# A change to a kernel

A Trainium2 kernel in Tile. Each change is traced through the code before it is run; then its result is given, and at the end why.

## The inputs

From the reference program:

~~~python
kernel_name = 'mk_seq_postln_d1_jaxref_r4_9f0d09'
~~~

The reference program's inputs, by name, type and shape:

~~~text
L0_attn_query: float32 [16, 512, 256]
L0_attn_wq: float32 [256, 256]
L0_attn_wk: float32 [256, 256]
L0_attn_wv: float32 [256, 256]
L0_attn_wo: float32 [256, 256]
L0_attn_Aq: float32 [256, 8]
L0_attn_Bq: float32 [8, 256]
L0_attn_Av: float32 [256, 8]
L0_attn_Bv: float32 [8, 256]
L0_ffn_W_exp: float32 [256, 1024]
L0_ffn_b_exp: float32 [1024]
L0_ffn_up_weights: float32 [10, 512, 2, 2]
L0_ffn_up_bias: float32 [1024]
L0_ffn_down_weights: float32 [10, 512, 2, 2]
L0_ffn_W_con: float32 [1024, 256]
L0_ffn_b_con: float32 [256]
L0_ffn_down_bias: float32 [256]
~~~

## The kernel

This version passes the check below.

~~~python
from collections import deque
from contextlib import ExitStack
import numpy as np
import concourse.bass as bass
import concourse.tile as tile
from concourse import mybir
from concourse.masks import make_identity
from concourse._compat import with_exitstack
F32 = mybir.dt.float32
BF16 = mybir.dt.bfloat16
AF = mybir.ActivationFunctionType
ALU = mybir.AluOpType
PSUM = bass.MemoryType.PSUM
P = 128
NH = 16
DH = 16
HG = 32
NG = P // HG
NS = 10
NSP = 7
LN_EPS = 1e-5
MASKED = -float(2**30)
HUGE = 3.0e38
LORA_SCALE = 32.0 / 8.0
QK_SCALE = 1.0 / DH**0.5
BEHIND = 3
@with_exitstack
def decoder_layer(
    ctx: ExitStack,
    tc: tile.TileContext,
    x: bass.AP,
    xT: bass.AP,
    wq: bass.AP,
    wk: bass.AP,
    wv: bass.AP,
    wo: bass.AP,
    aqT: bass.AP,
    bq: bass.AP,
    avT: bass.AP,
    bv: bass.AP,
    wexpT: bass.AP,
    coef_up: bass.AP,
    coef_dn: bass.AP,
    up_bias: bass.AP,
    wcon: bass.AP,
    b_con: bass.AP,
    down_bias: bass.AP,
    rope: bass.AP,
    perms: bass.AP,
    out: bass.AP,
):
    nc = tc.nc
    B, T, D = x.shape
    NT = T // P
    NC = D // P
    DHID = wcon.shape[0]
    NHC = DHID // P
    DA = D + 1
    NQ = NC * 2
    const = ctx.enter_context(tc.tile_pool(name="const", bufs=1))
    small = ctx.enter_context(tc.tile_pool(name="small", bufs=2))
    ring2 = ctx.enter_context(tc.tile_pool(name="ring2", bufs=2))
    zpool = ctx.enter_context(tc.tile_pool(name="z", bufs=3))
    ppool = ctx.enter_context(tc.tile_pool(name="probs", bufs=2))
    hpool = ctx.enter_context(tc.tile_pool(name="hid", bufs=1))
    ps_w = ctx.enter_context(tc.tile_pool(name="ps_w", bufs=3, space=PSUM))
    ps_a = ctx.enter_context(tc.tile_pool(name="ps_a", bufs=1, space=PSUM))
    ps_b = ctx.enter_context(tc.tile_pool(name="ps_b", bufs=1, space=PSUM))
    ps_pv = ctx.enter_context(tc.tile_pool(name="ps_pv", bufs=1, space=PSUM))
    def bank(name, shape):
        return ps_w.tile(shape, F32, tag="w", name=name)
    wqk = const.tile([P, NC, 2 * D], F32, name="wqk")
    wv_sb = const.tile([P, NC, D], F32, name="wv_sb")
    wo_sb = const.tile([P, NC, D], F32, name="wo_sb")
    rope_sb = const.tile([P, 2, T], F32, name="rope_sb")
    lora = const.tile([8, 4, D], F32, name="lora")
    for n, src in enumerate((aqT, bq, avT, bv)):
        nc.sync.dma_start(lora[:, n, :], src)
    nc.scalar.dma_start(wqk[:, :, 0:D], wq.rearrange("(c p) e -> p c e", p=P))
    nc.sync.dma_start(wqk[:, :, D : 2 * D], wk.rearrange("(c p) e -> p c e", p=P))
    xTs, zs = {}, {}
    def load_xT(b):
        xTs[b] = ring2.tile([P, NC, T], F32, tag="xT", name=f"xT_{b}")
        nc.sync.dma_start(xTs[b], xT[b].rearrange("(c p) t -> p c t", p=P))
    def load_x(b):
        zs[b] = zpool.tile([P, NT, D], F32, tag="z", name=f"z_{b}")
        nc.sync.dma_start(zs[b], x[b].rearrange("(t p) d -> p t d", p=P))
    load_xT(0)
    nc.scalar.dma_start(rope_sb, rope)
    nc.scalar.dma_start(wv_sb, wv.rearrange("(c p) e -> p c e", p=P))
    ya = hpool.tile([P, NHC, DA], F32, tag="h", name="ya")
    nc.scalar.dma_start(ya, wexpT.rearrange("(c p) d -> p c d", p=P))
    coefs = const.tile([P, 2, NS, NHC, 2], F32, name="coefs")
    nc.scalar.dma_start(coefs[:, 0], coef_up)
    nc.scalar.dma_start(coefs[:, 1], coef_dn)
    perm_sb = const.tile([P, NSP, P], F32, name="perm_sb")
    nc.scalar.dma_start(perm_sb, perms)
    ubias = const.tile([P, NHC], F32, name="ubias")
    nc.scalar.dma_start(ubias, up_bias)
    wdn = const.tile([P, NHC, D], F32, name="wdn")
    nc.scalar.dma_start(wdn, wcon.rearrange("(c p) d -> p c d", p=P))
    nc.scalar.dma_start(wo_sb, wo.rearrange("(c p) e -> p c e", p=P))
    bias2 = const.tile([P, 2, D], F32, name="bias2")
    nc.scalar.dma_start(bias2[:, 0, :], b_con.partition_broadcast(P))
    nc.scalar.dma_start(bias2[:, 1, :], down_bias.partition_broadcast(P))
    yb = const.tile([P, NHC, DA], F32, name="yb")
    wup = yb.rearrange("p c d -> p (c d)")[:, 0 : NC * DHID].rearrange(
        "p (c e) -> p c e", c=NC
    )
    hbias = const.tile([P, NHC], F32, name="hbias")
    ident = const.tile([P, P], F32, name="ident")
    make_identity(nc, ident)
    causal = const.tile([P, T], F32, name="causal")
    nc.gpsimd.memset(causal, 0.0)
    nc.gpsimd.affine_select(
        out=causal[:, T - P : T],
        in_=causal[:, T - P : T],
        pattern=[[-1, P]],
        compare_op=ALU.is_ge,
        fill=MASKED,
        base=0,
        channel_multiplier=1,
    )
    junk = const.tile([P, T], BF16, name="junk")
    ones_row = const.tile([NG, T], F32, name="ones_row")
    nc.gpsimd.memset(ones_row, 1.0)
    zero_row = const.tile([NG, T], F32, name="zero_row")
    nc.gpsimd.memset(zero_row, 0.0)
    power = const.tile([P, NT], F32, name="power")
    nc.gpsimd.memset(power, -0.5)
    for n, w_sb in ((0, wqk), (2, wv_sb)):
        for c in range(NC):
            pl = bank(f"pl_{n}_{c}", [P, D])
            nc.tensor.matmul(
                pl, lora[:, n, c * P : (c + 1) * P], lora[:, n + 1, :], start=True, stop=True
            )
            nc.vector.scalar_tensor_tensor(
                w_sb[:, c, 0:D], pl, LORA_SCALE, w_sb[:, c, 0:D], ALU.mult, ALU.add
            )
    nc.vector.tensor_scalar(wqk[:, :, 0:D], wqk[:, :, 0:D], QK_SCALE, None, ALU.mult)
    NR = 2
    qz, kz, vaugs, mxs = [], [], [], []
    for r in range(NR):
        qz.append([const.tile([P, 2, T], F32, name=f"qz{r}_{c}") for c in range(NC)])
        kz.append([const.tile([P, 2, T], F32, name=f"kz{r}_{c}") for c in range(NC)])
        for c in range(NC):
            nc.gpsimd.memset(qz[r][c][:, 1, :], 0.0)
            nc.gpsimd.memset(kz[r][c][:, 1, :], 0.0)
        vaug = const.tile([P, NT, NH, HG], F32, name=f"vaug{r}")
        nc.gpsimd.memset(vaug[:, :, :, DH:HG], 1.0)
        vaugs.append(vaug)
        mx = const.tile([P, NT, P], F32, name=f"mx{r}")
        nc.gpsimd.memset(mx, 0.0)
        mxs.append(mx)
    def slots(ap, first, count):
        return ap.rearrange("(g i) t -> g i t", i=HG)[:, first : first + count, :]
    for r in range(NR):
        for c in range(NC):
            nc.sync.dma_start(
                slots(kz[r][c][:, 1, :], 0, 1), ones_row.rearrange("g (o t) -> g o t", o=1)
            )
    def stage_matrix(side, s, c):
        off = small.tile([P, P], F32, tag="off", name=f"off_{side}_{s}_{c}")
        nc.gpsimd.tensor_scalar(
            off, perm_sb[:, s, :], coefs[:, side, s, c, 1:2], None, ALU.mult
        )
        m = small.tile([P, P], F32, tag="sm", name=f"sm_{side}_{s}_{c}")
        nc.vector.scalar_tensor_tensor(
            m, ident, coefs[:, side, s, c, 0:1], off, ALU.mult, ALU.add
        )
        return m
    def within_chunk(side, s, c, y, dst, cols):
        m = stage_matrix(side, s, c)
        pb = bank(f"pb_{side}_{s}_{c}", [P, cols])
        nc.tensor.matmul(pb, m, y[:, c, :], start=True, stop=True)
        nc.scalar.copy(dst[:, c, :], pb)
    def across_chunks(side, s, c, src, dst, cols):
        other = c ^ (1 << (s - NSP))
        t = small.tile([P, cols], F32, tag="cross", name=f"cross_{side}_{s}_{c}")
        nc.gpsimd.tensor_scalar(
            t, src[:, other, :], coefs[:, side, s, c, 1:2], None, ALU.mult
        )
        nc.vector.scalar_tensor_tensor(
            dst[:, c, :], src[:, c, :], coefs[:, side, s, c, 0:1], t, ALU.mult, ALU.add
        )
    def up_done(d):
        for half in range(2):
            pt = bank(f"ptw_{d}_{half}", [P, 4, P])
            for n in range(4):
                nc.tensor.transpose(
                    pt[:, n, :], ya[:, 4 * half + n, d * P : (d + 1) * P], ident
                )
            nc.vector.tensor_copy(
                wup[:, d, half * 4 * P : (half + 1) * 4 * P],
                pt.rearrange("p n q -> p (n q)"),
            )
    def fold_tasks():
        yd = ya[:, :, 0:D]
        for s in range(NSP):
            for c in range(NHC):
                dst = yb if s == NSP - 1 else ya
                yield lambda s=s, c=c, d=dst: within_chunk(0, s, c, ya, d, DA)
        for s in range(NSP, NS):
            src, dst = (yb, ya) if (s - NSP) % 2 == 0 else (ya, yb)
            for c in range(NHC):
                yield lambda s=s, c=c, a=src, d=dst: across_chunks(0, s, c, a, d, DA)
        yield lambda: nc.vector.tensor_add(
            hbias, ya[:, :, D : D + 1].rearrange("p c o -> p (c o)"), ubias
        )
        for d in range(NC):
            yield lambda d=d: up_done(d)
        for n, s in enumerate(range(NS - 1, NSP - 1, -1)):
            src, dst = (wdn, yd) if n % 2 == 0 else (yd, wdn)
            for c in range(NHC):
                yield lambda s=s, c=c, a=src, d=dst: across_chunks(1, s, c, a, d, D)
        for s in range(NSP - 1, -1, -1):
            src = yd if s == NSP - 1 else wdn
            for c in range(NHC):
                yield lambda s=s, c=c, a=src: within_chunk(1, s, c, a, wdn, D)
        yield lambda: nc.vector.tensor_add(bias2[:, 0, :], bias2[:, 0, :], bias2[:, 1, :])
    def project(b, side, c):
        pq = bank(f"pqk_{b}_{side}_{c}", [P, T])
        e = side * D + c * P
        for d in range(NC):
            nc.tensor.matmul(
                pq, wqk[:, d, e : e + P], xTs[b][:, d, :], start=(d == 0), stop=(d == NC - 1)
            )
        own = ring2.tile([P, T], F32, tag="own", name=f"own_{b}_{side}_{c}")
        nc.scalar.copy(own, pq)
        swap = ring2.tile([P, T], F32, tag="swap", name=f"swap_{b}_{side}_{c}")
        for e in range(2):
            nc.sync.dma_start(
                swap.rearrange("(i two) t -> i two t", two=2)[:, e, :],
                own.rearrange("(i two) t -> i two t", two=2)[:, 1 - e, :],
            )
        return own, swap
    def turn(b, side, c, own, swap):
        z = (qz, kz)[side][b % NR][c]
        nc.gpsimd.tensor_tensor(own, own, rope_sb[:, 0, :], ALU.mult)
        nc.gpsimd.tensor_tensor(swap, swap, rope_sb[:, 1, :], ALU.mult)
        nc.gpsimd.tensor_tensor(z[:, 0, :], own, swap, ALU.add)
        if side == 0:
            nc.sync.dma_start(z[:, 1, :], z[:, 0, :])
            nc.sync.dma_start(
                slots(z[:, 1, :], 0, 1), zero_row.rearrange("g (o t) -> g o t", o=1)
            )
        else:
            for g in range(NG):
                odd = slice(HG * g + DH, HG * (g + 1))
                nc.sync.dma_start(z[odd, 1, :], z[odd, 0, :])
            nc.sync.dma_start(
                slots(z[:, 0, :], DH, 1), ones_row.rearrange("g (o t) -> g o t", o=1)
            )
    def project_v(b, t):
        pv = bank(f"pvv_{b}_{t}", [P, D])
        for d in range(NC):
            nc.tensor.matmul(
                pv,
                xTs[b][:, d, t * P : (t + 1) * P],
                wv_sb[:, d, :],
                start=(d == 0),
                stop=(d == NC - 1),
            )
        nc.scalar.copy(vaugs[b % NR][:, t, :, 0:DH], pv.rearrange("p (h i) -> p h i", i=DH))
    def largest(b, c, par, t, pair):
        n = (t + 1) * P
        ps = ps_a.tile([P, 2, T], F32, tag="a", name=f"pm_{b}_{c}_{par}_{t}_{pair}")
        q, k = qz[b % NR][c], kz[b % NR][c]
        mms = []
        for i in range(2):
            g = 2 * pair + i
            rows = slice(HG * g, HG * g + (HG if par else DH))
            mms.append(
                lambda i=i, rows=rows: nc.tensor.matmul(
                    ps[:, i, 0:n],
                    q[rows, par, t * P : n],
                    k[rows, par, 0:n],
                    start=True,
                    stop=True,
                )
            )
        def after():
            for i in range(2):
                g = 2 * pair + i
                col = HG * g + (0 if par else DH)
                nc.vector.tensor_tensor_reduce(
                    out=junk[:, 0:n],
                    in0=ps[:, i, 0:n],
                    in1=causal[:, T - n : T],
                    scale=-1.0,
                    scalar=HUGE,
                    op0=ALU.add,
                    op1=ALU.min,
                    accum_out=mxs[c][:, t, col : col + 1],
                )
        return mms, after
    def place_largest(b, c):
        pt = bank(f"ptm_{b}_{c}", [P, NT, P])
        for t in range(NT):
            nc.tensor.transpose(pt[:, t, :], mxs[c][:, t, :], ident)
        mT = ring2.tile([P, T], F32, tag="mT", name=f"mT_{b}_{c}")
        nc.scalar.copy(mT, pt.rearrange("p t q -> p (t q)"))
        q = qz[b % NR][c]
        nc.sync.dma_start(slots(q[:, 0, :], DH, 1), slots(mT, DH, 1))
        nc.sync.dma_start(slots(q[:, 1, :], 0, 1), slots(mT, 0, 1))
    state = {}
    def weights(b, c, par, k, pair):
        n = T - k * P
        ps = ps_b.tile([P, 2, T], F32, tag="b", name=f"pe_{b}_{c}_{par}_{k}_{pair}")
        qt, kt = qz[b % NR][c], kz[b % NR][c]
        if pair == 0:
            state["pT"] = ppool.tile([P, NG, T], F32, tag="pT", name=f"pT_{b}_{c}_{par}_{k}")
        pT = state["pT"]
        mms = []
        for i in range(2):
            g = 2 * pair + i
            rows = slice(HG * g, HG * g + (HG if par else DH + 1))
            mms.append(
                lambda i=i, rows=rows: nc.tensor.matmul(
                    ps[:, i, 0:n],
                    kt[rows, par, k * P : (k + 1) * P],
                    qt[rows, par, k * P : T],
                    start=True,
                    stop=True,
                )
            )
        def after():
            nc.scalar.activation(
                pT[:, 2 * pair : 2 * pair + 2, 0:n], ps[:, :, 0:n], AF.Exp
            )
            nc.gpsimd.affine_select(
                out=pT[:, 2 * pair : 2 * pair + 2, 0:P],
                in_=pT[:, 2 * pair : 2 * pair + 2, 0:P],
                pattern=[[0, 2], [1, P]],
                compare_op=ALU.is_ge,
                fill=0.0,
                base=0,
                channel_multiplier=-1,
            )
        return mms, after, pT
    def weigh(b, c, par, k, pT):
        if k == 0:
            state["po"] = ps_pv.tile([P, T], F32, tag="pv", name=f"po_{b}_{c}_{par}")
        po = state["po"]
        n = T - k * P
        for g in range(NG):
            h = 2 * NG * c + 2 * g + par
            nc.tensor.matmul(
                po[HG * g : HG * (g + 1), k * P : T],
                vaugs[b % NR][:, k, h, :],
                pT[:, g, 0:n],
                start=(k == 0),
                stop=(k == NT - 1),
            )
        if k == NT - 1:
            normalize_heads(b, c, par, po)
    def normalize_heads(b, c, par, po):
        if (c, par) == (0, 0):
            state["o", b] = ring2.tile([P, NT, NH, DH], F32, tag="o", name=f"o_{b}", bufs=1)
        oT = ring2.tile([P, T], F32, tag="oT", name=f"oT_{b}_{c}_{par}")
        nc.scalar.copy(oT, po)
        state["back", b, c, par] = oT
    def turn_back(b, c, par):
        oT = state.pop(("back", b, c, par))
        pt = bank(f"pto_{b}_{c}_{par}", [P, NT, P])
        for t in range(NT):
            nc.tensor.transpose(pt[:, t, :], oT[:, t * P : (t + 1) * P], ident)
        heads = pt.rearrange("p t (g i) -> p t g i", i=HG)
        rec = small.tile([P, NT, NG, 1], F32, tag="rec", name=f"rec_{b}_{c}_{par}")
        nc.vector.reciprocal(rec, heads[:, :, :, DH : DH + 1])
        o = state["o", b].rearrange("p t (c g two) i -> p t c g two i", c=NC, two=2)
        nc.vector.tensor_tensor(
            o[:, :, c, :, par, :],
            heads[:, :, :, 0:DH],
            rec.to_broadcast([P, NT, NG, DH]),
            ALU.mult,
        )
    def project_out(b, t):
        of = state["o", b][:, t, :, :].rearrange("p h i -> p (h i)")
        pc = bank(f"ptc_{b}_{t}", [P, NC, P])
        for c in range(NC):
            nc.tensor.transpose(pc[:, c, :], of[:, c * P : (c + 1) * P], ident)
        ocT = small.tile([P, NC, P], F32, tag="ocT", name=f"ocT_{b}_{t}")
        nc.scalar.copy(ocT, pc)
        pw = bank(f"pwo_{b}_{t}", [P, D])
        for c in range(NC):
            nc.tensor.matmul(
                pw, ocT[:, c, :], wo_sb[:, c, :], start=(c == 0), stop=(c == NC - 1)
            )
        z = zs[b]
        nc.vector.tensor_add(z[:, t, :], pw, z[:, t, :])
        stats_of(1, b, t)
    def stats_of(which, b, t):
        if t == 0:
            state["stats", which, b] = small.tile(
                [P, NT, 2], F32, tag=f"stats{which}", name=f"stats{which}_{b}"
            )
        bn = small.tile([P, nc.vector.BN_STATS_DIM], F32, tag="bn", name=f"bn{which}_{b}_{t}")
        nc.vector.bn_stats(bn, zs[b][:, t, :])
        nc.vector.bn_aggr(state["stats", which, b][:, t, :], bn)
    def normalize(which, b):
        stats = state.pop(("stats", which, b))
        var = small.tile([P, NT], F32, tag="var", name=f"var{which}_{b}")
        nc.vector.tensor_scalar(var, stats[:, :, 1], LN_EPS, None, ALU.add)
        rstd = small.tile([P, NT], F32, tag="rstd", name=f"rstd{which}_{b}")
        nc.gpsimd.tensor_tensor(rstd, var, power, ALU.pow)
        for t in range(NT):
            nc.vector.tensor_scalar(
                zs[b][:, t, :],
                zs[b][:, t, :],
                stats[:, t, 0:1],
                rstd[:, t : t + 1],
                ALU.subtract,
                ALU.mult,
            )
    def turn_x1(b, c):
        if c == 0:
            state["x1T", b] = ring2.tile([P, NC, T], F32, tag="x1T", name=f"x1T_{b}", bufs=1)
        pt = bank(f"pt1_{b}_{c}", [P, NT, P])
        for t in range(NT):
            nc.tensor.transpose(pt[:, t, :], zs[b][:, t, c * P : (c + 1) * P], ident)
        nc.vector.tensor_copy(
            state["x1T", b][:, c, :], pt.rearrange("p t q -> p (t q)")
        )
        if c == NC - 1:
            nc.gpsimd.tensor_tensor(
                zs[b],
                zs[b],
                bias2[:, 0:1, :].to_broadcast([P, NT, D]),
                ALU.add,
            )
    def hidden(b, hc):
        if hc == 0:
            state["h", b] = hpool.tile([P, NHC, T], F32, tag="h", name=f"h_{b}")
        ph = bank(f"ph_{b}_{hc}", [P, T])
        for c in range(NC):
            nc.tensor.matmul(
                ph,
                wup[:, c, hc * P : (hc + 1) * P],
                state["x1T", b][:, c, :],
                start=(c == 0),
                stop=(c == NC - 1),
            )
        if hc % 2 == 0:
            nc.vector.tensor_copy(state["h", b][:, hc, :], ph)
        else:
            nc.scalar.copy(state["h", b][:, hc, :], ph)
    def gelus(b):
        h = state["h", b]
        for hc in range(NHC):
            nc.scalar.activation(
                h[:, hc, :], h[:, hc, :], AF.Gelu, bias=hbias[:, hc : hc + 1]
            )
    def contract(b, t, half):
        if half == 0:
            state["py"] = bank(f"py_{b}_{t}", [P, D])
        py = state["py"]
        for hc in range(half * NHC // 2, (half + 1) * NHC // 2):
            nc.tensor.matmul(
                py,
                state["h", b][:, hc, t * P : (t + 1) * P],
                wdn[:, hc, :],
                start=(hc == 0),
                stop=(hc == NHC - 1),
            )
        if half == 1:
            nc.vector.tensor_add(zs[b][:, t, :], py, zs[b][:, t, :])
            stats_of(2, b, t)
    def store(b):
        normalize(2, b)
        nc.sync.dma_start(out[b].rearrange("(t p) d -> p t d", p=P), zs[b])
    last = B * NQ + BEHIND + 12
    others = [[] for _ in range(last)]
    def add(s, f):
        others[max(s, 0)].append(f)
    def queue_project(b, side, c, s):
        def first(b=b, side=side, c=c):
            state["pr", b, side, c] = project(b, side, c)
        def second(b=b, side=side, c=c):
            turn(b, side, c, *state.pop(("pr", b, side, c)))
        add(s, first)
        add(s, second)
    for f in range(1):
        for side in range(2):
            for c in range(NC):
                own = project(0, side, c)
                turn(0, side, c, *own)
        for t in range(NT):
            project_v(0, t)
    fold = list(fold_tasks())
    for b in range(B):
        s = b * NQ
        if b + 1 < B:
            add(s, lambda b=b: load_xT(b + 1))
            for side in range(2):
                queue_project(b + 1, side, 0, s + 1)
            for side in range(2):
                queue_project(b + 1, side, 1, s + 3)
            for t in range(NT):
                add(s + 3, lambda b=b, t=t: project_v(b + 1, t))
        add(s + 2, lambda b=b: place_largest(b, 0))
        add(s + 3, lambda b=b: load_x(b))
        add(s + 4, lambda b=b: place_largest(b, 1))
        for n in range(NQ):
            add(s + BEHIND + n + 1, lambda b=b, n=n: turn_back(b, n // 2, n % 2))
        for t in range(NT):
            add(s + 7, lambda b=b, t=t: project_out(b, t))
        add(s + 7, lambda b=b: normalize(1, b))
        for c in range(NC):
            add(s + 8, lambda b=b, c=c: turn_x1(b, c))
        for hc in range(NHC):
            add(s + 8 if hc < 6 else s + 9, lambda b=b, hc=hc: hidden(b, hc))
        add(s + 9, lambda b=b: gelus(b))
        for t in range(NT):
            for half in range(2):
                add(s + 10 if t < 3 else s + 11, lambda b=b, t=t, h=half: contract(b, t, h))
        add(s + 11, lambda b=b: store(b))
    per_step = -(-len(fold) // 7)
    due = deque()
    for s in range(last):
        mine = others[s] + fold[s * per_step : (s + 1) * per_step]
        given = 0
        m, e = s, s - BEHIND
        for n in range(2 * NT):
            k, pair = n // 2, n % 2
            first, second = [], []
            if 0 <= e < B * NQ:
                b, c, par = e // NQ, e % NQ // 2, e % 2
                mms, after, pT = weights(b, c, par, k, pair)
                first += mms
                second.append(after)
                if pair == 1:
                    due.append((b, c, par, k, pT))
            if 0 <= m < B * NQ:
                b, c, par = m // NQ, m % NQ // 2, m % 2
                mms, after = largest(b, c, par, NT - 1 - k, 1 - pair)
                first += mms
                second.append(after)
            for f in first + second:
                f()
            if due and (pair == 0 or not first):
                weigh(*due.popleft())
            upto = len(mine) * (n + 1) // (2 * NT)
            for f in mine[given:upto]:
                f()
            given = upto
def butterfly_coefficients(w, transposed):
    ns, half = w.shape[:2]
    n = 2 * half
    unit = np.arange(n)
    laid = []
    for s in range(ns):
        stride = 1 << s
        bit = (unit >> s) & 1
        pair = (unit // (2 * stride)) * stride + unit % stride
        into = (s < NSP) != transposed
        other = w[s, pair, 1 - bit, bit] if into else w[s, pair, bit, 1 - bit]
        laid.append(np.stack([w[s, pair, bit, bit], other], axis=-1))
    laid = np.stack(laid).reshape(ns, n // P, P, 2)
    return np.ascontiguousarray(laid.transpose(2, 0, 1, 3))
def rope_table(length):
    i = np.arange(0, DH, 2, dtype=np.float32) / np.float32(DH)
    theta = np.arange(length, dtype=np.float32)[:, None] / np.float32(10000.0) ** i[None, :]
    cos, sin = np.cos(theta), np.sin(theta)
    table = np.stack([np.stack([cos, cos], -1), np.stack([-sin, sin], -1)], axis=1)
    table = table.reshape(length, 2, DH).astype(np.float32).transpose(2, 1, 0)
    return np.tile(table, (P // DH, 1, 1))
def partner_matrices():
    m = np.zeros((P, NSP, P), np.float32)
    unit = np.arange(P)
    for s in range(NSP):
        m[unit, s, unit ^ (1 << s)] = 1.0
    return m
def kernel(**inputs):
    import concourse.bacc as bacc
    from concourse.bass_utils import run_bass_kernel_spmd
    given = {k: np.asarray(v) for k, v in inputs.items()}
    attn = {k[len("L0_attn_") :]: v for k, v in given.items() if k.startswith("L0_attn_")}
    ffn = {k[len("L0_ffn_") :]: v for k, v in given.items() if k.startswith("L0_ffn_")}
    x = attn["query"]
    feeds = {
        "x": x,
        "xT": x.transpose(0, 2, 1),
        "wq": attn["wq"],
        "wk": attn["wk"],
        "wv": attn["wv"],
        "wo": attn["wo"],
        "aqT": attn["Aq"].T,
        "bq": attn["Bq"],
        "avT": attn["Av"].T,
        "bv": attn["Bv"],
        "wexpT": np.concatenate([ffn["W_exp"].T, ffn["b_exp"][:, None]], axis=1),
        "coef_up": butterfly_coefficients(ffn["up_weights"], False),
        "coef_dn": butterfly_coefficients(ffn["down_weights"], True),
        "up_bias": ffn["up_bias"].reshape(-1, P).T,
        "wcon": ffn["W_con"],
        "b_con": ffn["b_con"],
        "down_bias": ffn["down_bias"],
        "rope": rope_table(x.shape[1]),
        "perms": partner_matrices(),
    }
    nc = bacc.Bacc("TRN2", target_bir_lowering=False, num_devices=1)
    arrays, args = {}, []
    for name, a in feeds.items():
        a = np.ascontiguousarray(a)
        arrays[f"in_{name}"] = a
        args.append(
            nc.dram_tensor(
                f"in_{name}", a.shape, mybir.dt.from_np(a.dtype), kind="ExternalInput"
            ).ap()
        )
    out = nc.dram_tensor("out_y", x.shape, F32, kind="ExternalOutput").ap()
    with tile.TileContext(nc) as tc, tc.manual_schedule(engines={mybir.EngineType.PE}):
        decoder_layer(tc, *args, out)
    r = run_bass_kernel_spmd(nc, [arrays], core_ids=[0])
    return r.results[0]["out_y"]
~~~

## The check

Each version is built for the chip and then run in the instruction-level simulator with its race detector on. The run must end, and the outputs must be finite and agree with the reference within bounds. A version can fail by a data race, a semaphore race, a deadlock, NaN or inf, wrong values, a read of memory that it has not written, or a refusal by the build. The simulator fills memory that was never written with NaN and refuses most reads of bytes that still belong to an earlier tile. Tile gives a tile its slot at its first write; tiles of one tag take their slots in the order in which the code first writes them, while other ready work may be reordered; a deadlock over slots is found when the kernel is built.

## Change 1, to the kernel above

~~~diff
--- before.py
+++ after.py
@@ -61,7 +61,7 @@
     small = ctx.enter_context(tc.tile_pool(name="small", bufs=2))
     ring2 = ctx.enter_context(tc.tile_pool(name="ring2", bufs=2))
     zpool = ctx.enter_context(tc.tile_pool(name="z", bufs=3))
-    ppool = ctx.enter_context(tc.tile_pool(name="probs", bufs=2))
+    ppool = ctx.enter_context(tc.tile_pool(name="probs", bufs=3))
     hpool = ctx.enter_context(tc.tile_pool(name="hid", bufs=1))
     ps_w = ctx.enter_context(tc.tile_pool(name="ps_w", bufs=3, space=PSUM))
     ps_a = ctx.enter_context(tc.tile_pool(name="ps_a", bufs=1, space=PSUM))
@@ -138,7 +138,7 @@
                 w_sb[:, c, 0:D], pl, LORA_SCALE, w_sb[:, c, 0:D], ALU.mult, ALU.add
             )
     nc.vector.tensor_scalar(wqk[:, :, 0:D], wqk[:, :, 0:D], QK_SCALE, None, ALU.mult)
-    NR = 2
+    NR = 3
     qz, kz, vaugs, mxs = [], [], [], []
     for r in range(NR):
         qz.append([const.tile([P, 2, T], F32, name=f"qz{r}_{c}") for c in range(NC)])
@@ -146,10 +146,12 @@
         for c in range(NC):
             nc.gpsimd.memset(qz[r][c][:, 1, :], 0.0)
             nc.gpsimd.memset(kz[r][c][:, 1, :], 0.0)
+    for r in range(2):
         vaug = const.tile([P, NT, NH, HG], F32, name=f"vaug{r}")
         nc.gpsimd.memset(vaug[:, :, :, DH:HG], 1.0)
         vaugs.append(vaug)
-        mx = const.tile([P, NT, P], F32, name=f"mx{r}")
+    for c in range(NC):
+        mx = const.tile([P, NT, P], F32, name=f"mx{c}")
         nc.gpsimd.memset(mx, 0.0)
         mxs.append(mx)
     def slots(ap, first, count):
@@ -159,65 +161,74 @@
             nc.sync.dma_start(
                 slots(kz[r][c][:, 1, :], 0, 1), ones_row.rearrange("g (o t) -> g o t", o=1)
             )
-    def stage_matrix(side, s, c):
-        off = small.tile([P, P], F32, tag="off", name=f"off_{side}_{s}_{c}")
-        nc.gpsimd.tensor_scalar(
-            off, perm_sb[:, s, :], coefs[:, side, s, c, 1:2], None, ALU.mult
-        )
-        m = small.tile([P, P], F32, tag="sm", name=f"sm_{side}_{s}_{c}")
-        nc.vector.scalar_tensor_tensor(
-            m, ident, coefs[:, side, s, c, 0:1], off, ALU.mult, ALU.add
-        )
-        return m
     def within_chunk(side, s, c, y, dst, cols):
-        m = stage_matrix(side, s, c)
-        pb = bank(f"pb_{side}_{s}_{c}", [P, cols])
-        nc.tensor.matmul(pb, m, y[:, c, :], start=True, stop=True)
-        nc.scalar.copy(dst[:, c, :], pb)
+        parts = {}
+        def begin():
+            off = small.tile([P, P], F32, tag="off", name=f"off_{side}_{s}_{c}")
+            nc.gpsimd.tensor_scalar(
+                off, perm_sb[:, s, :], coefs[:, side, s, c, 1:2], None, ALU.mult
+            )
+            m = small.tile([P, P], F32, tag="sm", name=f"sm_{side}_{s}_{c}", bufs=3)
+            nc.vector.scalar_tensor_tensor(
+                m, ident, coefs[:, side, s, c, 0:1], off, ALU.mult, ALU.add
+            )
+            parts["m"] = m
+        def rest():
+            pb = bank(f"pb_{side}_{s}_{c}", [P, cols])
+            nc.tensor.matmul(pb, parts["m"], y[:, c, :], start=True, stop=True)
+            nc.scalar.copy(dst[:, c, :], pb)
+        return begin, rest
     def across_chunks(side, s, c, src, dst, cols):
         other = c ^ (1 << (s - NSP))
-        t = small.tile([P, cols], F32, tag="cross", name=f"cross_{side}_{s}_{c}")
-        nc.gpsimd.tensor_scalar(
-            t, src[:, other, :], coefs[:, side, s, c, 1:2], None, ALU.mult
+        parts = {}
+        def begin():
+            t = small.tile([P, cols], F32, tag="cross", name=f"cross_{side}_{s}_{c}", bufs=3)
+            nc.gpsimd.tensor_scalar(
+                t, src[:, other, :], coefs[:, side, s, c, 1:2], None, ALU.mult
+            )
+            parts["t"] = t
+        def rest():
+            nc.vector.scalar_tensor_tensor(
+                dst[:, c, :], src[:, c, :], coefs[:, side, s, c, 0:1], parts["t"],
+                ALU.mult, ALU.add,
+            )
+        return begin, rest
+    def up_done(d, half):
+        pt = bank(f"ptw_{d}_{half}", [P, 4, P])
+        for n in range(4):
+            nc.tensor.transpose(pt[:, n, :], ya[:, 4 * half + n, d * P : (d + 1) * P], ident)
+        nc.vector.tensor_copy(
+            wup[:, d, half * 4 * P : (half + 1) * 4 * P],
+            pt.rearrange("p n q -> p (n q)"),
         )
-        nc.vector.scalar_tensor_tensor(
-            dst[:, c, :], src[:, c, :], coefs[:, side, s, c, 0:1], t, ALU.mult, ALU.add
-        )
-    def up_done(d):
-        for half in range(2):
-            pt = bank(f"ptw_{d}_{half}", [P, 4, P])
-            for n in range(4):
-                nc.tensor.transpose(
-                    pt[:, n, :], ya[:, 4 * half + n, d * P : (d + 1) * P], ident
-                )
-            nc.vector.tensor_copy(
-                wup[:, d, half * 4 * P : (half + 1) * 4 * P],
-                pt.rearrange("p n q -> p (n q)"),
-            )
     def fold_tasks():
         yd = ya[:, :, 0:D]
+        def idle():
+            pass
         for s in range(NSP):
             for c in range(NHC):
-                dst = yb if s == NSP - 1 else ya
-                yield lambda s=s, c=c, d=dst: within_chunk(0, s, c, ya, d, DA)
+                yield within_chunk(0, s, c, ya, yb if s == NSP - 1 else ya, DA)
         for s in range(NSP, NS):
             src, dst = (yb, ya) if (s - NSP) % 2 == 0 else (ya, yb)
             for c in range(NHC):
-                yield lambda s=s, c=c, a=src, d=dst: across_chunks(0, s, c, a, d, DA)
-        yield lambda: nc.vector.tensor_add(
+                yield across_chunks(0, s, c, src, dst, DA)
+        yield idle, lambda: nc.vector.tensor_add(
             hbias, ya[:, :, D : D + 1].rearrange("p c o -> p (c o)"), ubias
         )
         for d in range(NC):
-            yield lambda d=d: up_done(d)
+            for half in range(2):
+                yield idle, lambda d=d, half=half: up_done(d, half)
         for n, s in enumerate(range(NS - 1, NSP - 1, -1)):
             src, dst = (wdn, yd) if n % 2 == 0 else (yd, wdn)
             for c in range(NHC):
-                yield lambda s=s, c=c, a=src, d=dst: across_chunks(1, s, c, a, d, D)
+                yield across_chunks(1, s, c, src, dst, D)
         for s in range(NSP - 1, -1, -1):
             src = yd if s == NSP - 1 else wdn
             for c in range(NHC):
-                yield lambda s=s, c=c, a=src: within_chunk(1, s, c, a, wdn, D)
-        yield lambda: nc.vector.tensor_add(bias2[:, 0, :], bias2[:, 0, :], bias2[:, 1, :])
+                yield within_chunk(1, s, c, src, wdn, D)
+        yield idle, lambda: nc.vector.tensor_add(
+            bias2[:, 0, :], bias2[:, 0, :], bias2[:, 1, :]
+        )
     def project(b, side, c):
         pq = bank(f"pqk_{b}_{side}_{c}", [P, T])
         e = side * D + c * P
@@ -226,7 +237,7 @@
                 pq, wqk[:, d, e : e + P], xTs[b][:, d, :], start=(d == 0), stop=(d == NC - 1)
             )
         own = ring2.tile([P, T], F32, tag="own", name=f"own_{b}_{side}_{c}")
-        nc.scalar.copy(own, pq)
+        nc.vector.tensor_copy(own, pq)
         swap = ring2.tile([P, T], F32, tag="swap", name=f"swap_{b}_{side}_{c}")
         for e in range(2):
             nc.sync.dma_start(
@@ -234,10 +245,15 @@
                 own.rearrange("(i two) t -> i two t", two=2)[:, 1 - e, :],
             )
         return own, swap
-    def turn(b, side, c, own, swap):
+    def turn(b, side, c, step):
+        own, swap = state["pr", b, side, c]
         z = (qz, kz)[side][b % NR][c]
-        nc.gpsimd.tensor_tensor(own, own, rope_sb[:, 0, :], ALU.mult)
-        nc.gpsimd.tensor_tensor(swap, swap, rope_sb[:, 1, :], ALU.mult)
+        if step == 0:
+            nc.gpsimd.tensor_tensor(own, own, rope_sb[:, 0, :], ALU.mult)
+            return
+        if step == 1:
+            nc.gpsimd.tensor_tensor(swap, swap, rope_sb[:, 1, :], ALU.mult)
+            return
         nc.gpsimd.tensor_tensor(z[:, 0, :], own, swap, ALU.add)
         if side == 0:
             nc.sync.dma_start(z[:, 1, :], z[:, 0, :])
@@ -261,10 +277,11 @@
                 start=(d == 0),
                 stop=(d == NC - 1),
             )
-        nc.scalar.copy(vaugs[b % NR][:, t, :, 0:DH], pv.rearrange("p (h i) -> p h i", i=DH))
-    def largest(b, c, par, t, pair):
+        nc.scalar.copy(vaugs[b % 2][:, t, :, 0:DH], pv.rearrange("p (h i) -> p h i", i=DH))
+    def largest(b, c, par, t, pair, other=0):
         n = (t + 1) * P
-        ps = ps_a.tile([P, 2, T], F32, tag="a", name=f"pm_{b}_{c}_{par}_{t}_{pair}")
+        pool, tag = (ps_b, "b") if other else (ps_a, "a")
+        ps = pool.tile([P, 2, T], F32, tag=tag, name=f"pm_{b}_{c}_{par}_{t}_{pair}")
         q, k = qz[b % NR][c], kz[b % NR][c]
         mms = []
         for i in range(2):
@@ -304,9 +321,10 @@
         nc.sync.dma_start(slots(q[:, 0, :], DH, 1), slots(mT, DH, 1))
         nc.sync.dma_start(slots(q[:, 1, :], 0, 1), slots(mT, 0, 1))
     state = {}
-    def weights(b, c, par, k, pair):
+    def weights(b, c, par, k, pair, other=0):
         n = T - k * P
-        ps = ps_b.tile([P, 2, T], F32, tag="b", name=f"pe_{b}_{c}_{par}_{k}_{pair}")
+        pool, tag = (ps_a, "a") if other else (ps_b, "b")
+        ps = pool.tile([P, 2, T], F32, tag=tag, name=f"pe_{b}_{c}_{par}_{k}_{pair}")
         qt, kt = qz[b % NR][c], kz[b % NR][c]
         if pair == 0:
             state["pT"] = ppool.tile([P, NG, T], F32, tag="pT", name=f"pT_{b}_{c}_{par}_{k}")
@@ -347,7 +365,7 @@
             h = 2 * NG * c + 2 * g + par
             nc.tensor.matmul(
                 po[HG * g : HG * (g + 1), k * P : T],
-                vaugs[b % NR][:, k, h, :],
+                vaugs[b % 2][:, k, h, :],
                 pT[:, g, 0:n],
                 start=(k == 0),
                 stop=(k == NT - 1),
@@ -375,13 +393,16 @@
             rec.to_broadcast([P, NT, NG, DH]),
             ALU.mult,
         )
-    def project_out(b, t):
+    def turn_heads(b, t):
         of = state["o", b][:, t, :, :].rearrange("p h i -> p (h i)")
         pc = bank(f"ptc_{b}_{t}", [P, NC, P])
         for c in range(NC):
             nc.tensor.transpose(pc[:, c, :], of[:, c * P : (c + 1) * P], ident)
         ocT = small.tile([P, NC, P], F32, tag="ocT", name=f"ocT_{b}_{t}")
         nc.scalar.copy(ocT, pc)
+        state["ocT", b, t] = ocT
+    def project_out(b, t):
+        ocT = state.pop(("ocT", b, t))
         pw = bank(f"pwo_{b}_{t}", [P, D])
         for c in range(NC):
             nc.tensor.matmul(
@@ -398,13 +419,21 @@
         bn = small.tile([P, nc.vector.BN_STATS_DIM], F32, tag="bn", name=f"bn{which}_{b}_{t}")
         nc.vector.bn_stats(bn, zs[b][:, t, :])
         nc.vector.bn_aggr(state["stats", which, b][:, t, :], bn)
-    def normalize(which, b):
-        stats = state.pop(("stats", which, b))
-        var = small.tile([P, NT], F32, tag="var", name=f"var{which}_{b}")
-        nc.vector.tensor_scalar(var, stats[:, :, 1], LN_EPS, None, ALU.add)
-        rstd = small.tile([P, NT], F32, tag="rstd", name=f"rstd{which}_{b}")
-        nc.gpsimd.tensor_tensor(rstd, var, power, ALU.pow)
-        for t in range(NT):
+    def spread(which, b, t0=0, t1=None):
+        t1 = NT if t1 is None else t1
+        stats = state["stats", which, b]
+        if t0 == 0:
+            state["rstd", which, b] = (
+                small.tile([P, NT], F32, tag="var", name=f"var{which}_{b}"),
+                small.tile([P, NT], F32, tag="rstd", name=f"rstd{which}_{b}"),
+            )
+        var, rstd = state["rstd", which, b]
+        nc.vector.tensor_scalar(var[:, t0:t1], stats[:, t0:t1, 1], LN_EPS, None, ALU.add)
+        nc.gpsimd.tensor_tensor(rstd[:, t0:t1], var[:, t0:t1], power[:, t0:t1], ALU.pow)
+    def normalize(which, b, t0=0, t1=None):
+        t1 = NT if t1 is None else t1
+        stats, rstd = state["stats", which, b], state["rstd", which, b][1]
+        for t in range(t0, t1):
             nc.vector.tensor_scalar(
                 zs[b][:, t, :],
                 zs[b][:, t, :],
@@ -441,10 +470,13 @@
                 start=(c == 0),
                 stop=(c == NC - 1),
             )
-        if hc % 2 == 0:
-            nc.vector.tensor_copy(state["h", b][:, hc, :], ph)
+        h = state["h", b][:, hc, :]
+        if b + 1 == B:
+            nc.scalar.activation(h, ph, AF.Gelu, bias=hbias[:, hc : hc + 1])
+        elif hc % 2 == 0:
+            nc.vector.tensor_copy(h, ph)
         else:
-            nc.scalar.copy(state["h", b][:, hc, :], ph)
+            nc.scalar.copy(h, ph)
     def gelus(b):
         h = state["h", b]
         for hc in range(NHC):
@@ -469,81 +501,108 @@
     def store(b):
         normalize(2, b)
         nc.sync.dma_start(out[b].rearrange("(t p) d -> p t d", p=P), zs[b])
-    last = B * NQ + BEHIND + 12
-    others = [[] for _ in range(last)]
-    def add(s, f):
-        others[max(s, 0)].append(f)
-    def queue_project(b, side, c, s):
-        def first(b=b, side=side, c=c):
-            state["pr", b, side, c] = project(b, side, c)
-        def second(b=b, side=side, c=c):
-            turn(b, side, c, *state.pop(("pr", b, side, c)))
-        add(s, first)
-        add(s, second)
-    for f in range(1):
-        for side in range(2):
-            for c in range(NC):
-                own = project(0, side, c)
-                turn(0, side, c, *own)
+    def finish_tile(b, t):
+        spread(2, b, t, t + 1)
+        normalize(2, b, t, t + 1)
+        nc.sync.dma_start(out[b, t * P : (t + 1) * P, :], zs[b][:, t, :])
+    per = 2 * NT * NQ
+    behind = 2 * NT * BEHIND
+    last = B * per + behind + 64
+    head = 10
+    others = {s: [] for s in range(-head, last)}
+    holes = {}
+    def add(s, f, *args):
+        others[s].append(lambda: f(*args))
+    def start_projection(b, side, c):
+        state["pr", b, side, c] = project(b, side, c)
+    for side in range(2):
+        for c in range(NC):
+            start_projection(0, side, c)
+    for t in range(NT):
+        project_v(0, t)
+    for i, (c, side) in enumerate((c, side) for c in range(NC) for side in range(2)):
+        for step in range(3):
+            add(-head + 2 * i + step // 2, turn, 0, side, c, step)
+    for b in range(B):
+        s = b * per
+        if b + 1 < B:
+            add(s, load_xT, b + 1)
+            holes.setdefault(s + 10, [])
+            for i, (c, side) in enumerate((c, side) for c in range(NC) for side in range(2)):
+                holes[s + 10].append(
+                    lambda b=b, side=side, c=c: start_projection(b + 1, side, c)
+                )
+                for step in range(3):
+                    add(s + 11 + 3 * i + step, turn, b + 1, side, c, step)
+            for t, at in enumerate((25, 26, 26, 27)):
+                add(s + at, project_v, b + 1, t)
+        add(s + 8, load_x, b)
+        add(s + 17, place_largest, b, 0)
+        add(s + 33, place_largest, b, 1)
+        for n in range(NQ):
+            add(s + behind + 2 * NT * n + 11, turn_back, b, n // 2, n % 2)
         for t in range(NT):
-            project_v(0, t)
-    fold = list(fold_tasks())
-    for b in range(B):
-        s = b * NQ
+            add(s + 60 + t, turn_heads, b, t)
+            add(s + 61 + t, project_out, b, t)
+        add(s + 64, spread, 1, b)
+        add(s + 65, normalize, 1, b)
+        for c in range(NC):
+            add(s + 66, turn_x1, b, c)
+        for hc in range(NHC):
+            add(s + 67 + hc, hidden, b, hc)
         if b + 1 < B:
-            add(s, lambda b=b: load_xT(b + 1))
-            for side in range(2):
-                queue_project(b + 1, side, 0, s + 1)
-            for side in range(2):
-                queue_project(b + 1, side, 1, s + 3)
-            for t in range(NT):
-                add(s + 3, lambda b=b, t=t: project_v(b + 1, t))
-        add(s + 2, lambda b=b: place_largest(b, 0))
-        add(s + 3, lambda b=b: load_x(b))
-        add(s + 4, lambda b=b: place_largest(b, 1))
-        for n in range(NQ):
-            add(s + BEHIND + n + 1, lambda b=b, n=n: turn_back(b, n // 2, n % 2))
-        for t in range(NT):
-            add(s + 7, lambda b=b, t=t: project_out(b, t))
-        add(s + 7, lambda b=b: normalize(1, b))
-        for c in range(NC):
-            add(s + 8, lambda b=b, c=c: turn_x1(b, c))
-        for hc in range(NHC):
-            add(s + 8 if hc < 6 else s + 9, lambda b=b, hc=hc: hidden(b, hc))
-        add(s + 9, lambda b=b: gelus(b))
+            holes.setdefault(s + 74, []).insert(0, lambda b=b: gelus(b))
         for t in range(NT):
             for half in range(2):
-                add(s + 10 if t < 3 else s + 11, lambda b=b, t=t, h=half: contract(b, t, h))
-        add(s + 11, lambda b=b: store(b))
-    per_step = -(-len(fold) // 7)
+                add(s + 77 + 2 * t + half, contract, b, t, half)
+            if b + 1 == B:
+                add(s + 79 + 2 * t, finish_tile, b, t)
+        if b + 1 < B:
+            add(s + 84, spread, 2, b)
+            add(s + 85, store, b)
+    fold = list(fold_tasks())
+    upto = per * 2
+    ahead = 0
+    given = 0
     due = deque()
-    for s in range(last):
-        mine = others[s] + fold[s * per_step : (s + 1) * per_step]
-        given = 0
-        m, e = s, s - BEHIND
-        for n in range(2 * NT):
-            k, pair = n // 2, n % 2
-            first, second = [], []
-            if 0 <= e < B * NQ:
-                b, c, par = e // NQ, e % NQ // 2, e % 2
-                mms, after, pT = weights(b, c, par, k, pair)
+    for s in range(-head, last):
+        first, second = [], []
+        m, e = s, s - behind
+        has_m, has_e = 0 <= m < B * per, 0 <= e < B * per
+        for halves in ((0, 1) if has_m != has_e else (0,)):
+            if has_m != has_e and s % 2:
+                break
+            if has_e:
+                n, u = divmod(e, 2 * NT)
+                b, c, par = n // NQ, n % NQ // 2, n % 2
+                k, pair = u // 2, (u + halves) % 2
+                mms, after, pT = weights(b, c, par, k, pair, halves)
                 first += mms
                 second.append(after)
                 if pair == 1:
-                    due.append((b, c, par, k, pT))
-            if 0 <= m < B * NQ:
-                b, c, par = m // NQ, m % NQ // 2, m % 2
-                mms, after = largest(b, c, par, NT - 1 - k, 1 - pair)
+                    due.append((s, (b, c, par, k, pT)))
+            if has_m:
+                n, u = divmod(m, 2 * NT)
+                b, c, par = n // NQ, n % NQ // 2, n % 2
+                k, pair = u // 2, (u + halves) % 2
+                mms, after = largest(b, c, par, NT - 1 - k, 1 - pair, halves)
                 first += mms
                 second.append(after)
-            for f in first + second:
-                f()
-            if due and (pair == 0 or not first):
-                weigh(*due.popleft())
-            upto = len(mine) * (n + 1) // (2 * NT)
-            for f in mine[given:upto]:
-                f()
-            given = upto
+        for f in first + second:
+            f()
+        while due and due[0][0] + 2 <= s:
+            weigh(*due.popleft()[1])
+        for f in others[s]:
+            f()
+        for f in holes.get(s, ()):
+            f()
+        to = len(fold) * (s + head + 1) // (upto + head)
+        while given < min(to, len(fold)):
+            while ahead < min(given + 3, len(fold)):
+                fold[ahead][0]()
+                ahead += 1
+            fold[given][1]()
+            given += 1
 def butterfly_coefficients(w, transposed):
     ns, half = w.shape[:2]
     n = 2 * half
@@ -610,7 +669,10 @@
             ).ap()
         )
     out = nc.dram_tensor("out_y", x.shape, F32, kind="ExternalOutput").ap()
-    with tile.TileContext(nc) as tc, tc.manual_schedule(engines={mybir.EngineType.PE}):
+    E = mybir.EngineType
+    with tile.TileContext(nc) as tc, tc.manual_schedule(
+        engines={E.PE, E.DVE, E.Activation, E.Pool, E.SP}
+    ):
         decoder_layer(tc, *args, out)
     r = run_bass_kernel_spmd(nc, [arrays], core_ids=[0])
     return r.results[0]["out_y"]
~~~

### Trace

1. Hunks in order.
 - `probs` goes from 2 to 3 slots.
 - `NR` goes from 2 to 3 for `qz`/`kz`; `vaug` and `mx` stay at two each.
 - `within_chunk` and `across_chunks` become `(begin, rest)` pairs. Tags `sm` and `cross` get 3 slots; `off` keeps the 2 of `small`.
 - `up_done` is split by half.
 - `project` copies `own` on VectorE instead of ScalarE.
 - `turn` becomes three steps.
 - `vaugs` is indexed by `b % 2`; `largest` and `weights` can use the other PSUM pool.
 - `project_out` is split and `ocT` is carried in `state`; `normalize` is split into `spread` and `normalize`.
 - `hidden` applies Gelu directly for the last batch.
 - The main loop runs from `-head` with `others`, `holes` and a 3-task fold lookahead.
 - `manual_schedule` now covers PE, DVE, Activation, Pool and SP, not PE alone.

2. Sizes. NH*DH gives D=256, so NC=2. The four `project_v` times give NT=4, T=512. The `hidden` and `contract` times fit NHC=8.
 - const: wqk 4096, wv 2048, wo 2048, rope 4096, lora 4096, coefs 1280, perms 3584, ubias 32, wdn 8192, bias2 2048, yb 8224, hbias 32, ident 512, causal 2048, junk 1024, ones 2048, zeros 2048, power 32. That is 47488. Adding qz 24576, kz 24576, vaug 16384 and mx 4096 gives 117120.
 - small: off 1024, sm 1536, cross 3*1056=3168, rec 128, ocT 2048, stats 128, bn 64, var and rstd 128, giving 8224.
 - ring2: xT 8192 and six of 4096, giving 32768.
 - z 12288, probs 24576, hpool 16384.
 - The total is 211360 bytes against 208 KiB = 212992. It fits by 1632 bytes on this count; the Trainium skill's SBUF page calls the 208 KiB approximate.

3. PSUM: `ps_w` 3 banks, `ps_a` 2 (4 KiB tile), `ps_b` 2, `ps_pv` 1. That is 8, unchanged. The swapped pools hold the same [P, 2, T] shape, so tags `a` and `b` keep their size.

4. Fold lookahead, data side. Can an early `begin` of `across_chunks` read a chunk not yet produced? Before `rest` of task i, begins up to i+2 are out.
 - Stage 9, c=0 reads chunk 4 and is begun before `rest` of stage 8, c=6. Chunk 4 is already written.
 - Stage 9, c=1 reads chunk 5, begun before `rest` of c=7. Also written.
 - Stage 8 reads 2 and 3; stage 7 reads 1 and 0 of `yb`, all written.
 - On side 1 the first stage reads `wdn`, from its load; the next ones read 2, 3 and then 1, 0.
 The begins of `within_chunk` read only constants. Values are preserved.

5. Fold lookahead, slot side. `sm` and `cross` need three live tiles and have three: begin i+2 needs task i-1 released, and its `rest` was written earlier. `off` has two slots. `off_(i+2)` on Pool needs `off_i` released, whose only reader is the DVE `scalar_tensor_tensor` in `begin` i. Taken alone this moves forward, provided DVE can reach that instruction. What stands before it on DVE?

6. The prologue. `for side ... for c ...: start_projection(0, side, c)` calls `project` four times with no `turn` between. Each writes a fresh `own` by `nc.vector.tensor_copy(own, pq)` and a fresh `swap` by SP DMAs. Both tags have 2 slots from `ring2`. Call them own1 (side 0, c0), own2 (side 0, c1), own3 (side 1, c0) and own4 (side 1, c1). own3's copy is its first write, so it waits for own1 or own2 to be released. The old prologue called `turn` after every `project`, and DVE and Pool were not held to a manual order.

7. When is own1 released? Its last reader is `nc.gpsimd.tensor_tensor(z[:, 0, :], own, swap, ALU.add)`, step 2 of `turn`. `add(-head + 2 * i + step // 2, ...)` with i=0 puts steps 0 and 1 at s=-10 and step 2 at s=-9. own2 has i=2 (order c, then side), so its step 2 is at s=-5. own1 is the earlier release.

8. What does Pool get between? At s=-10 `has_m` and `has_e` are false and `due` is empty, so `others[-10]` runs first: Pool steps 0 and 1 for own1. Then the fold: 56 + 24 + 1 + 4 + 24 + 56 + 1 = 166 tasks, `upto` = 64, `to` = 166*1//74 = 2. With `given` = 0 the inner loop runs begins 0, 1 and 2 before the first `rest`:
 - Pool: off0, off1, off2.
 - DVE: m0, m1, m2.
 All of this precedes step 2 of own1 at s=-9.

9. Queues in written order:
 - DVE: copy own1, copy own2, copy own3, copy own4, m0, m1, m2.
 - Pool: own1 step 0, own1 step 1, off0, off1, off2, and later own1 step 2.
 Is there a cycle? off2 takes a slot of `off`, so it waits for m0 (or m1). m0 stands behind copy own3 on DVE. Copy own3 waits for own1's release, hence own1 step 2. Own1 step 2 stands behind off2 on Pool. This is closed: off2 -> m0 -> copy own3 -> own1 step 2 -> off2.

10. Can the cycle be escaped? Reordering would lift it, by sending m0 before copy own3 or step 2 before off2. The change names both `E.DVE` and `E.Pool` in `manual_schedule`, whose use for PE in the starting kernel is to keep written order. Its implementation is not printed. On the chip the Trainium skill's TensorE page ("TensorE: Matmul & The Clock Gate") gives VectorE strict FIFO and GPSIMD per-core strict FIFO, so a queue emitted in that order does not pass the waiting instruction. A third `off` slot is absent: `bufs=3` was put on `sm` only. ScalarE offers no way out either, since the `own` copy has moved to DVE.

11. Does the same shape occur later? `holes[s + 10]` starts all four projections of b+1, and the first step 2 comes at s+13. Fold tasks run about 2.2 per step from s+10 to s+13, each begin putting `off` on Pool and its consumer on DVE behind copy own3. With b=0 the fold is still active at s=10, so a second cycle of the same kind stands there.

12. Remaining places.
 - `ocT` has two slots. `turn_heads` t+1 at s+61+t is added after `project_out` t in the loop for each t, so at most two are alive.
 - `vaugs[b % 2]` for b+1 is written at s+25, where b-1's last `weigh` is near s-32+24+32+2 = s+26. Values are protected only if that last read is written before the overwrite, because Tile orders these accesses by written order. Corrected count: batch b-1's weights end at e = s-1, that is step s+23, with `weigh` done by s+25 and before `others[s+25]`. This closes.
 - `hidden` for the last batch reads PSUM on ScalarE with a [P,1] bias, which is legal.

13. Weighing. The space fits narrowly and the fold's data order holds. The fault met first is the ring of step 9. It depends only on written order and slot counts, so it holds on every timing, and the build's slot allocation should meet it before any simulation. The remaining doubt is whether manual scheduling keeps strict order on DVE and Pool. The forecast is a deadlock over the `own` and `off` slots.

Verdict before the run: it deadlocks (chance of passing: 7 in 100).

### Result

The version deadlocked.

~~~text
DeadlockException: Deadlock detected!
Tile own_0_1_0_206 (needed by I-207, InstTensorCopy from kernel.py::240) is waiting for a slot of tag 'own' of pool 'ring2' (bufs=2); all of that tag's slots are held by own_0_0_0_190, own_0_0_1_198.
Tile off_0_0_2_245 (needed by I-246, InstTensorScalarPtr from kernel.py::168) is waiting for a slot of tag 'off' of pool 'small' (bufs=2); all of that tag's slots are held by off_0_0_0_237, off_0_0_1_241.
If the tiles on a line above must be live at the same time, raise bufs= for their tag or give some of them another tag.
  line 673, in kernel: with tile.TileContext(nc) as tc, tc.manual_schedule(
~~~

## Trying a fix

Step 9 holds: own_0_1_0_206 (I-207) is copy own3, its two slots held by own_0_0_0_190 and own_0_0_1_198; off_0_0_2_245 (I-246) is off2, held by off_0_0_0_237 and off_0_0_1_241. Each third projection needs an earlier `turn` written first, also in step 11's `holes`.

~~~diff
--- before.py
+++ after.py
@@ -516,10 +516,8 @@
     def start_projection(b, side, c):
         state["pr", b, side, c] = project(b, side, c)
-    for side in range(2):
-        for c in range(NC):
-            start_projection(0, side, c)
     for t in range(NT):
         project_v(0, t)
     for i, (c, side) in enumerate((c, side) for c in range(NC) for side in range(2)):
+        add(-head + 2 * max(i - 1, 0), start_projection, 0, side, c)
         for step in range(3):
             add(-head + 2 * i + step // 2, turn, 0, side, c, step)
@@ -528,7 +526,6 @@
         if b + 1 < B:
             add(s, load_xT, b + 1)
-            holes.setdefault(s + 10, [])
             for i, (c, side) in enumerate((c, side) for c in range(NC) for side in range(2)):
-                holes[s + 10].append(
+                holes.setdefault(s + 10 + 3 * max(i - 1, 0), []).append(
                     lambda b=b, side=side, c=c: start_projection(b + 1, side, c)
                 )
~~~

Projections 2 and 3 now follow step 2 of turns 0 and 1: in the prologue at -8 and -6 after -9 and -7, later at s+13 and s+16, where `holes` runs after `others`. At most two `own` and two `swap` tiles live, so written order needs no third slot. The other tags count out likewise. No space is added; a fault hidden behind the build error remains the risk. Chance of passing: 85 in 100.

The patched version passed the check.

The pass confirms the build and the simulated values; the patched version was not run on a chip. For the check, the patch cures the fault: the third and fourth projections follow releases in written order. It gives up having all four projections of a batch open together and keeps every slot count. The later ring at `holes` was mended too, but no run tested either hunk alone.

## Why change 1 failed

With VectorE and Pool in written order, a tile's first write must not precede a release that its slot needs when that release is queued behind work depending on the write. That order is attributed to `manual_schedule`, whose code is not printed. The two waits in the message fit it, and so does the pass once the order was changed.

In the passing kernel each prologue `turn` followed its `project`, the `own` copy was on ScalarE, and only PE was scheduled manually.

On a chip. The build stops while the instructions are being ordered, so no program exists and nothing reaches a chip.

The trace in hindsight. Steps 6 to 9 decided it, and they hold. One remark in step 10 is wrong: `bufs=3` was not put on `sm` only, since `cross` has it too, as steps 1 and 5 say. The ring is untouched by this, because `off` does keep two slots. Step 10 rested on the unprinted working of `manual_schedule`, and the result settles that doubt for this case. The second ring of step 11, at `holes[s + 10]` with b=0, was not reached in the failing version. The patched version spaces those projections as well, at s+10, s+13 and s+16, so its pass does not show whether that ring alone would have stopped the build. It keeps the space total of step 2, since no tile or slot count changes.

To carry over. When manual scheduling is extended to more engines and work is started earlier, walk each engine's written order up to every slot-limited first write, and check that the release it needs is neither behind that write on the same queue nor behind any wait, for a slot or for data, that depends on that write or on work queued behind it. Count all tags together: here `own` and `off`, each with two slots, closed the ring.
